# Phase C (second attention layer): the RMS scale moves out of the query input and into the clamp of the query L2 norm

A Trainium2 kernel in raw Bass, reviewed for correctness before it was run.

## The reference

~~~python
import numpy as np
import jax
import jax.numpy as jnp
def _softmax(x, axis=-1):
    return jax.nn.softmax(x, axis=axis)
def _gelu(x):
    return jax.nn.gelu(x, approximate=True)
def _silu(x):
    return jax.nn.silu(x)
def _sigmoid(x):
    return jax.nn.sigmoid(x)
def _layernorm(x, axis=-1, eps=1e-05):
    m = jnp.mean(x, axis=axis, keepdims=True)
    v = jnp.var(x, axis=axis, keepdims=True)
    return (x - m) / jnp.sqrt(v + eps)
def _scatter_add(tgt, idx, src, axis=0):
    return tgt.at[idx].add(src)
def _segment_sum(src, seg, n):
    return jax.ops.segment_sum(src, seg, n)
kernel_name = 'mk_xattn_seq_d2_seqx_r4_de43a6'
def setup_inputs(seed: int=0):
    np.random.seed(seed)
    _w = jnp.asarray
    def _rec_inputs():
        import jax
        import jax.numpy as jnp
        _rk = jax.random.key(seed)
        x = -0.0002928 + 1 * jax.random.normal(jax.random.fold_in(_rk, 1), (16, 128, 256), jnp.float32)
        _lenS = 128 - jax.random.randint(jax.random.fold_in(_rk, 7), (16,), 0, max(1, 128 // 4) + 1, jnp.int32)
        _lenS2 = 128 - jax.random.randint(jax.random.fold_in(_rk, 8), (16,), 0, max(1, 128 // 4) + 1, jnp.int32)
        _ctx_768P = jax.random.normal(jax.random.fold_in(_rk, 11), (16, 16, 192), jnp.float32)
        _ctx_768c = jax.random.dirichlet(jax.random.fold_in(_rk, 511), 0.3 * jnp.ones((16,), jnp.float32), (16, 128))
        _ctx_768t = jnp.einsum('bsk,bkd->bsd', _ctx_768c, _ctx_768P)
        _ctx_768t = _ctx_768t * jax.lax.rsqrt(jnp.mean(jnp.square(_ctx_768t)) + 1e-12) * 0.953939
        ctx_768 = 2.09791e-05 + 1.00001 * (_ctx_768t + 0.3 * jax.random.normal(jax.random.fold_in(_rk, 611), (16, 128, 192), jnp.float32))
        return (x, ctx_768)
    x, ctx_768 = _rec_inputs()
    def _L0_xattn_setup():
        import jax, jax.numpy as jnp
        import numpy as np
        DIM1, DIM2, H = (256, 192, 16)
        HID = 4 * DIM1
        EPS = 1e-05
        def layernorm(x, w, b):
            mu = jnp.mean(x, axis=-1, keepdims=True)
            var = jnp.mean((x - mu) ** 2, axis=-1, keepdims=True)
            return (x - mu) * jax.lax.rsqrt(var + EPS) * w + b
        key = jax.random.key(seed)
        ks = jax.random.split(key, 12)
        s1 = 1.0 / np.sqrt(DIM1)
        s2 = 1.0 / np.sqrt(DIM2)
        sh = 1.0 / np.sqrt(HID)
        return {'x': jax.random.normal(ks[0], (4, 256, DIM1), jnp.float32), 'y': jax.random.normal(ks[1], (4, 256, DIM2), jnp.float32), 'ln1_w': jnp.ones((DIM1,), jnp.float32), 'ln1_b': jnp.zeros((DIM1,), jnp.float32), 'ln2_w': jnp.ones((DIM2,), jnp.float32), 'ln2_b': jnp.zeros((DIM2,), jnp.float32), 'ln3_w': jnp.ones((DIM1,), jnp.float32), 'ln3_b': jnp.zeros((DIM1,), jnp.float32), 'Wq': jax.random.uniform(ks[2], (DIM1, DIM1), jnp.float32, -s1, s1), 'Wkv': jax.random.uniform(ks[3], (DIM2, 2 * DIM1), jnp.float32, -s2, s2), 'Wproj': jax.random.uniform(ks[4], (DIM1, DIM1), jnp.float32, -s1, s1), 'bproj': jnp.zeros((DIM1,), jnp.float32), 'W1': jax.random.uniform(ks[5], (DIM1, HID), jnp.float32, -s1, s1), 'b1': jnp.zeros((HID,), jnp.float32), 'W2': jax.random.uniform(ks[6], (HID, DIM1), jnp.float32, -sh, sh), 'b2': jnp.zeros((DIM1,), jnp.float32)}
    _L0_xattn_all = _L0_xattn_setup()
    _L0_xattn_in = {k: v for k, v in _L0_xattn_all.items() if k in ('ln1_w', 'ln1_b', 'ln2_w', 'ln2_b', 'ln3_w', 'ln3_b', 'Wq', 'Wkv', 'Wproj', 'bproj', 'W1', 'b1', 'W2', 'b2')}
    del _L0_xattn_all
    def _L1_xattn_setup():
        import jax, jax.numpy as jnp
        import numpy as np
        EPS_RMS = 1e-05
        EPS_L2 = 1e-12
        MAX_SEQ_LEN = 1024
        D_Q, D_KV, N_HEADS = (256, 192, 16)
        HEAD_DIM = D_Q // N_HEADS
        def _rope_tables(head_dim, max_len):
            inv_freq = 1.0 / 10000.0 ** (np.arange(0, head_dim, 2, dtype=np.float32) / head_dim)
            t = np.arange(max_len, dtype=np.float32)
            freqs = np.einsum('i,j->ij', t, inv_freq)
            emb = np.concatenate([freqs, freqs], axis=-1)
            return (jnp.asarray(np.cos(emb)), jnp.asarray(np.sin(emb)))
        def _rotate(x, cos, sin):
            T = x.shape[1]
            c = cos[:T][None, :, None, :]
            s = sin[:T][None, :, None, :]
            x1, x2 = jnp.split(x, 2, axis=-1)
            return x * c + jnp.concatenate([-x2, x1], axis=-1) * s
        key = jax.random.key(seed)
        ks = jax.random.split(key, 6)
        B, T_dec, T_enc = (4, 128, 512)
        x = jax.random.normal(ks[0], (B, T_dec, D_Q), dtype=jnp.float32)
        encoder_out = jax.random.normal(ks[1], (B, T_enc, D_KV), dtype=jnp.float32)
        sq = 1.0 / np.sqrt(D_Q)
        skv = 1.0 / np.sqrt(D_KV)
        norm_w = jnp.ones((D_Q,), dtype=jnp.float32)
        wq = jax.random.normal(ks[2], (D_Q, D_Q), dtype=jnp.float32) * sq
        wkv = jax.random.normal(ks[3], (D_KV, 2 * D_Q), dtype=jnp.float32) * skv
        wout = jax.random.normal(ks[4], (D_Q, D_Q), dtype=jnp.float32) * sq
        return {'x': x, 'encoder_out': encoder_out, 'norm_w': norm_w, 'wq': wq, 'wkv': wkv, 'wout': wout}
    _L1_xattn_all = _L1_xattn_setup()
    _L1_xattn_in = {k: v for k, v in _L1_xattn_all.items() if k in ('norm_w', 'wq', 'wkv', 'wout')}
    del _L1_xattn_all
    return {'x': x, 'ctx_768': ctx_768, 'L0_xattn_ln1_w': _L0_xattn_in['ln1_w'], 'L0_xattn_ln1_b': _L0_xattn_in['ln1_b'], 'L0_xattn_ln2_w': _L0_xattn_in['ln2_w'], 'L0_xattn_ln2_b': _L0_xattn_in['ln2_b'], 'L0_xattn_ln3_w': _L0_xattn_in['ln3_w'], 'L0_xattn_ln3_b': _L0_xattn_in['ln3_b'], 'L0_xattn_Wq': _L0_xattn_in['Wq'], 'L0_xattn_Wkv': _L0_xattn_in['Wkv'], 'L0_xattn_Wproj': _L0_xattn_in['Wproj'], 'L0_xattn_bproj': _L0_xattn_in['bproj'], 'L0_xattn_W1': _L0_xattn_in['W1'], 'L0_xattn_b1': _L0_xattn_in['b1'], 'L0_xattn_W2': _L0_xattn_in['W2'], 'L0_xattn_b2': _L0_xattn_in['b2'], 'L1_xattn_norm_w': _L1_xattn_in['norm_w'], 'L1_xattn_wq': _L1_xattn_in['wq'], 'L1_xattn_wkv': _L1_xattn_in['wkv'], 'L1_xattn_wout': _L1_xattn_in['wout']}
def reference(x, ctx_768, L0_xattn_ln1_w, L0_xattn_ln1_b, L0_xattn_ln2_w, L0_xattn_ln2_b, L0_xattn_ln3_w, L0_xattn_ln3_b, L0_xattn_Wq, L0_xattn_Wkv, L0_xattn_Wproj, L0_xattn_bproj, L0_xattn_W1, L0_xattn_b1, L0_xattn_W2, L0_xattn_b2, L1_xattn_norm_w, L1_xattn_wq, L1_xattn_wkv, L1_xattn_wout):
    import jax
    import jax.numpy as jnp
    def _L0_xattn_ref(x, y, ln1_w, ln1_b, ln2_w, ln2_b, ln3_w, ln3_b, Wq, Wkv, Wproj, bproj, W1, b1, W2, b2):
        import jax, jax.numpy as jnp
        import numpy as np
        DIM1, DIM2, H = (256, 192, 16)
        HID = 4 * DIM1
        EPS = 1e-05
        def layernorm(x, w, b):
            mu = jnp.mean(x, axis=-1, keepdims=True)
            var = jnp.mean((x - mu) ** 2, axis=-1, keepdims=True)
            return (x - mu) * jax.lax.rsqrt(var + EPS) * w + b
        B, N1, C1 = x.shape
        hd = C1 // H
        scale = hd ** (-0.5)
        xn = layernorm(x, ln1_w, ln1_b)
        yn = layernorm(y, ln2_w, ln2_b)
        q = (xn @ Wq).reshape(B, N1, H, hd).transpose(0, 2, 1, 3)
        kv = (yn @ Wkv).reshape(B, y.shape[1], 2, H, hd)
        k = kv[:, :, 0].transpose(0, 2, 1, 3)
        v = kv[:, :, 1].transpose(0, 2, 1, 3)
        attn = jax.nn.softmax(jnp.einsum('bhqd,bhkd->bhqk', q, k) * scale, axis=-1)
        o = jnp.einsum('bhqk,bhkd->bhqd', attn, v).transpose(0, 2, 1, 3).reshape(B, N1, C1)
        x = x + (o @ Wproj + bproj)
        h = jax.nn.gelu(layernorm(x, ln3_w, ln3_b) @ W1 + b1, approximate=False)
        x = x + (h @ W2 + b2)
        return x
    def _L1_xattn_ref(x, encoder_out, norm_w, wq, wkv, wout):
        import jax, jax.numpy as jnp
        import numpy as np
        EPS_RMS = 1e-05
        EPS_L2 = 1e-12
        MAX_SEQ_LEN = 1024
        D_Q, D_KV, N_HEADS = (256, 192, 16)
        HEAD_DIM = D_Q // N_HEADS
        def _rope_tables(head_dim, max_len):
            inv_freq = 1.0 / 10000.0 ** (np.arange(0, head_dim, 2, dtype=np.float32) / head_dim)
            t = np.arange(max_len, dtype=np.float32)
            freqs = np.einsum('i,j->ij', t, inv_freq)
            emb = np.concatenate([freqs, freqs], axis=-1)
            return (jnp.asarray(np.cos(emb)), jnp.asarray(np.sin(emb)))
        def _rotate(x, cos, sin):
            T = x.shape[1]
            c = cos[:T][None, :, None, :]
            s = sin[:T][None, :, None, :]
            x1, x2 = jnp.split(x, 2, axis=-1)
            return x * c + jnp.concatenate([-x2, x1], axis=-1) * s
        B, T_dec, _ = x.shape
        T_enc = encoder_out.shape[1]
        cos, sin = _rope_tables(HEAD_DIM, MAX_SEQ_LEN)
        residual = x
        xn = x * jax.lax.rsqrt(jnp.mean(x * x, axis=-1, keepdims=True) + EPS_RMS) * norm_w
        q = (xn @ wq).reshape(B, T_dec, N_HEADS, HEAD_DIM)
        kv = (encoder_out @ wkv).reshape(B, T_enc, 2, N_HEADS, HEAD_DIM)
        k, v = (kv[:, :, 0], kv[:, :, 1])
        q = _rotate(q, cos, sin)
        k = _rotate(k, cos, sin)
        q = q / jnp.maximum(jnp.linalg.norm(q, axis=-1, keepdims=True), EPS_L2)
        k = k / jnp.maximum(jnp.linalg.norm(k, axis=-1, keepdims=True), EPS_L2)
        scale = jnp.sqrt(jnp.float32(HEAD_DIM))
        logits = jnp.einsum('bqhd,bkhd->bhqk', q, k) * scale
        attn = jax.nn.softmax(logits, axis=-1)
        out = jnp.einsum('bhqk,bkhd->bqhd', attn, v).reshape(B, T_dec, D_Q)
        return residual + out @ wout
    x = _L0_xattn_ref(x, ctx_768, L0_xattn_ln1_w, L0_xattn_ln1_b, L0_xattn_ln2_w, L0_xattn_ln2_b, L0_xattn_ln3_w, L0_xattn_ln3_b, L0_xattn_Wq, L0_xattn_Wkv, L0_xattn_Wproj, L0_xattn_bproj, L0_xattn_W1, L0_xattn_b1, L0_xattn_W2, L0_xattn_b2)
    x = _L1_xattn_ref(x, ctx_768, L1_xattn_norm_w, L1_xattn_wq, L1_xattn_wkv, L1_xattn_wout)
    return x
_drawn_inputs = setup_inputs
def setup_inputs(seed=0):
    import zlib
    import numpy as np
    out = dict(_drawn_inputs(seed))
    spreads = {'L0_xattn_ln1_w': (1.0, 0.6),
     'L0_xattn_ln1_b': (0.0, 0.8),
     'L0_xattn_ln2_w': (1.0, 0.6),
     'L0_xattn_ln2_b': (0.0, 0.1),
     'L0_xattn_ln3_w': (1.0, 0.2),
     'L0_xattn_ln3_b': (0.0, 0.432),
     'L0_xattn_bproj': (0.0, 0.1),
     'L0_xattn_b1': (0.0, 0.294),
     'L0_xattn_b2': (0.0, 0.1),
     'L1_xattn_norm_w': (1.0, 0.6)}
    factors = {'L0_xattn_Wq': 3.159}
    for name, (base, spread) in spreads.items():
        noise = np.random.default_rng([zlib.crc32(name.encode()), seed]).standard_normal(out[name].shape)
        drawn = base * np.exp(spread * noise) if base else spread * noise
        out[name] = jnp.asarray(drawn.astype(out[name].dtype))
    for name, factor in factors.items():
        out[name] = (out[name] * factor).astype(out[name].dtype)
    return out
~~~

## The kernel before

This version passed the check below.

Parts that the change does not touch are left out, as marked.

~~~python
import concourse.bass as bass
from concourse import mybir
from contextlib import ExitStack
fp32 = mybir.dt.float32
fp32r = mybir.dt.float32r
ALU = mybir.AluOpType
ACT = mybir.ActivationFunctionType
AX = mybir.AxisListType
NB, TOK, C1, C2, H = 16, 128, 256, 192, 16
HD = C1 // H
HID = 4 * C1
KT = C1 // 128
C2B = C2 - 128
NG = 4
GH = H // NG
MH = 128 // HD
VW = HD + 1
HM = HID // 128
NP = NB // 2
EPS = 1e-5
EPS_L2 = 1e-12
STEPS_A = NB + 6
RING = 3
AHEAD = 4
WARM_EARLY, WARM_LATE = 14, 26
STEPS_C = NB + 7
LOADED = 16
HI_LO = ((0, 0), (0, 1), (1, 0))
QUARTERS = 4
# ... lines 30 to 33 left out
def wait(eng, sem, count):
    if not known(count) or count > 0:
        eng.wait_ge(sem, count)
def upto(tile):
    return min(tile, NB) if known(tile) else tile
def at(step, *numbers):
    for s in numbers:
        step(s // 2, s % 2)
def pipeline(eng, step, first, stop, peeled=6, behind=NB):
    at(step, *range(first, peeled))
    with eng.Fori(0, (behind - peeled) // 2) as i:
# ... lines 45 to 47 left out
def build(nc, x, ctx, ln1_w, ln1_b, ln2_w, ln2_b, ln3_w, ln3_b, Wq, Wkv, Wproj, bproj, W1, b1, W2, b2,
          norm_w, wq, wkv, wout, rope, halves, picks, out):
    es = ExitStack()
    with es:
        def sb(name, *shape, dtype=fp32):
            return es.enter_context(nc.sbuf_tensor(name, list(shape), dtype))
        def ps(name):
            return es.enter_context(nc.psum_tensor(name, [128, 512], fp32))
        def sem(name):
            return es.enter_context(nc.semaphore(name))
        ident = sb("ident", 128, 128)
        eps_t = sb("eps_t", 128, 2)
        minus_half = sb("minus_half", 128, 2 * H)
        x_all = sb("x_all", 128, NB, C1)
        ctx_in = sb("ctx_in", 128, AHEAD, 2 * 128)
        xn = sb("xn", 128, 2, C1)
        yn = sb("yn", 128, 2, 2 * 128)
        inT = sb("inT", 128, 2, 4, TOK)
        qkT = sb("qkT", 128, RING, 4, TOK)
        masked = sb("masked", 128, RING, 4, 2, TOK)
        pair = masked[:, :, 0:KT, :, :]
        vals = sb("vals", 128, 2, H, VW)
        rot_a, rot_b, rot_sq, qk_unit = (sb(n, 128, 512) for n in ("rot_a", "rot_b", "rot_sq", "qk_unit"))
        PT = sb("PT", 128, NG, 512)
        oT = sb("oT", 128, 512)
        on = sb("on", 128, C1)
# ... lines 74 to 108 left out
        halves_t = sb("halves_t", 128, 2)
        rope_t = sb("rope_t", 128, 2, HD)
        W1_hi, W1_lo = (sb(n, 128, KT, HID, dtype=fp32r) for n in ("W1_hi", "W1_lo"))
        W2_hi, W2_lo = (sb(n, 128, HM, C1, dtype=fp32r) for n in ("W2_hi", "W2_lo"))
        lnT_hi, lnT_lo = (sb(n, 128, KT, 2 * TOK, dtype=fp32r) for n in ("lnT_hi", "lnT_lo"))
        hT_hi, hT_lo = (sb(n, 128, HM, 2 * TOK, dtype=fp32r) for n in ("hT_hi", "hT_lo"))
        hT = W1_s[:, :, :].rearrange("p k (m n) -> p (k m) n", n=2 * TOK)
        b_xn = qk_unit[:, :].rearrange("p (j c) -> p j c", j=2)
        b_stats_t, b_mean_var = sb("b_stats_t", 128, 2, 6), sb("b_mean_var", 128, 2, 2)
        b_var_eps, b_rstd_t = sb("b_var_eps", 128, 2), sb("b_rstd_t", 128, 2)
        mean_sq = sb("mean_sq", 128, 2, 1)
        mean_sq_eps = sb("mean_sq_eps", 128, 2, 1)
        rms_inv = sb("rms_inv", 128, 2, 1)
        x_sq = W2_s[:, HM - 1, :]
        rot = W2_s[:, 0:4, :].rearrange("p (j k) n -> p j (k n)", j=2)
        norm_sq, norm_sq_min, norm_inv = (sb(n, 128, 2, 2 * H) for n in ("norm_sq", "norm_sq_min", "norm_inv"))
        banks_s = es.enter_context(nc.psum_tensor("banks_s", [128, 4, 512], fp32))
        bank_s = [banks_s[:, n, :] for n in range(4)]
        bank_o = ps("bank_o")
        bank_y = ps("bank_y")
        bank_t = ps("bank_t")
        bank_qk = ps("bank_qk")
        in_loaded = [sem(f"in_loaded{j}") for j in range(AHEAD)]
        w_att_loaded, w_out_loaded, w_mlp_loaded, w_b1_loaded = sem("w_att"), sem("w_out"), sem("w_mlp"), sem("w_b1")
        halves_loaded, w1_loaded, bproj_loaded, rope_loaded, act_warm = (
# ... lines 134 to 144 left out
        A, C = att_sems("a"), att_sems("c")
# ... lines 146 to 157 left out
        block = es.enter_context(nc.Block())
        def tile_of(t):
            return x_all[:, bass.ds(t, 1), :].rearrange("p b c -> p (b c)")
        def heads(ap, n=H):
# ... lines 162 to 175 left out
        def _(sp):
            def load_in(t, j, loaded):
                if loaded is in_loaded:
                    sp.dma_start(tile_of(t), x[bass.ds(t, 1)].rearrange("b p c -> p (b c)")).then_inc(loaded[j], LOADED)
                sp.dma_start(ctx_in[:, j, 0:C2], ctx[bass.ds(t, 1)].rearrange("b p c -> p (b c)")).then_inc(loaded[j], LOADED)
            load_in(0, 0, in_loaded)
# ... lines 182 to 195 left out
            for t in range(AHEAD, NB):
                sp.wait_ge(A["norm_done"], 2 * (t - AHEAD) + 2)
                load_in(t, t % AHEAD, in_loaded)
                if t == AHEAD:
# ... lines 200 to 204 left out
                elif t == AHEAD + 4:
# ... lines 206 to 208 left out
                    sp.dma_start(wkv_s[0:C2B, 1, :], wkv[128:C2, :]).then_inc(w_mlp_loaded, LOADED)
            def step_c(p, j):
                s = 2 * p + j
                if ok(s + 2):
                    sp.wait_ge(C["in_transposed"], s + 1)
                    load_in(s + 2, j, c_loaded)
                if ok(s - 7):
                    sp.wait_ge(C["res_ready"], s - 6)
                    sp.dma_start(out[bass.ds(s - 7, 1)].rearrange("b p c -> p (b c)"), y_out[:, 1 - j, :])\
                        .then_inc(c_stored[1 - j], LOADED)
            sp.wait_ge(A["norm_done"], 2 * NB)
            for j in range(2):
                load_in(j, j, c_loaded)
            pipeline(sp, step_c, 0, STEPS_C, peeled=8, behind=NB - 2)
            for j in range(2):
                sp.wait_ge(c_stored[j], NP * LOADED)
        @block.gpsimd
        def _(pool):
            nc.gpsimd.memset(ident[:, :], 0.0).then_inc(ident_ready, 1)
            nc.gpsimd.memset(minus_half[:, :], -0.5).then_inc(const_ready, 1)
            nc.gpsimd.memset(eps_t[:, :], EPS).then_inc(const_ready, 1)
            pool.wait_ge(ident_ready, 1)
            nc.gpsimd.affine_select(out=ident[:, :], in_=ident[:, :], compare_op=ALU.not_equal, fill=1.0, base=0,
                                    pattern=[[-1, 128]], channel_multiplier=1).then_inc(ident_ready, 1)
            nc.gpsimd.memset(vals[:, :, :, :], 1.0).then_inc(ones_ready, 1)
            def inverse_std(t):
                if ok(t):
                    j = t % 2
                    pool.wait_ge(A["stats_ready"], 2 * t + 2)
                    nc.gpsimd.tensor_tensor(var_eps[:, j, :], mean_var[:, j, 1:4:2], eps_t[:, :], ALU.add)\
                        .then_inc(A["var_ready"], 1)
                    pool.wait_ge(A["var_ready"], t + 1)
                    nc.gpsimd.tensor_tensor(rstd[:, j, :], var_eps[:, j, :], minus_half[:, 0:2], ALU.pow)\
                        .then_inc(A["rstd_ready"], 1)
            def residual_bias(t):
                if ok(t):
                    pool.wait_ge(a_centred, 2 * t + 1)
                    if t == 0:
                        pool.wait_ge(bproj_loaded, LOADED)
                    nc.gpsimd.tensor_tensor(tile_of(t), tile_of(t), bproj_row[:, :], ALU.add)\
                        .then_inc(A["bias_added"], 1)
            def masked_pool(t):
                if ok(t):
                    r = t % RING
                    pool.wait_ge(a_qk_ready, t + 1)
                    wait(pool, a_shifted, t - 2)
                    for half in (1,):
                        ones = halves_t[:, half:half + 1].unsqueeze(2).broadcast_to([128, 4, TOK])
                        nc.gpsimd.tensor_tensor(masked[:, r, :, half, :], qkT[:, r, :, :], ones, ALU.mult).then_inc(a_masked_pool, 1)
            def step_a(s):
                inverse_std(s)
                residual_bias(s)
                masked_pool(s - 1)
            pool.wait_ge(const_ready, 2)
            inverse_std(0)
            inverse_std(1)
            pool.wait_ge(halves_loaded, 2 * LOADED)
            residual_bias(0)
            inverse_std(2)
            masked_pool(0)
            residual_bias(1)
            residual_bias(2)
            inverse_std(3)
            masked_pool(1)
            residual_bias(3)
            masked_pool(2)
# ... lines 275 to 277 left out
            def inverse_std_b(p):
                pool.wait_ge(b_stats, 2 * p + 2)
                nc.gpsimd.tensor_tensor(b_var_eps[:, :], b_mean_var[:, :, 1], eps_t[:, :], ALU.add).then_inc(b_var, 1)
                pool.wait_ge(b_var, p + 1)
                nc.gpsimd.tensor_tensor(b_rstd_t[:, :], b_var_eps[:, :], minus_half[:, 0:2], ALU.pow).then_inc(b_rstd, 1)
            def residual_bias_b(p):
                pool.wait_ge(b_norm, 2 * p + 2)
                for j in range(2):
                    nc.gpsimd.tensor_tensor(tile_of(2 * p + j), tile_of(2 * p + j), b2_row[:, :], ALU.add).then_inc(b_bias, 1)
            for s in range(5, NB + 1):
                step_a(s)
                if s == 8:
                    pool.wait_ge(w_mlp_loaded, 5 * LOADED)
                if 8 <= s < 12:
                    nc.gpsimd.tensor_copy(W2_hi[:, part(s - 8), :], W2_s[:, part(s - 8), :]).then_inc(w2_hi_done, 1)
                if 12 <= s < NB:
                    u = s - 12
                    pool.wait_ge(w2_hi_done, u + 1)
                    nc.gpsimd.tensor_tensor(W2_lo[:, part(u), :], W2_s[:, part(u), :], W2_hi[:, part(u), :].bitcast(fp32),
                                            ALU.subtract).then_inc(w2_lo_done, 1)
                if s == 12:
                    inverse_std_b(0)
                elif s == NB - 1:
                    residual_bias_b(0)
            inverse_std_b(1)
            pool.wait_ge(b_bias, 2)
            residual_bias_b(1)
            with pool.Fori(0, NP - 2) as i:
                inverse_std_b(i + 2)
                residual_bias_b(i + 2)
            def rms(t, j):
                if ok(t):
                    pool.wait_ge(C["stats_ready"], t + 1)
                    nc.gpsimd.tensor_tensor(mean_sq_eps[:, j, :], mean_sq[:, j, :], eps_t[:, 0:1], ALU.add)\
                        .then_inc(C["var_ready"], 1)
                    pool.wait_ge(C["var_ready"], t + 1)
                    nc.gpsimd.tensor_tensor(rms_inv[:, j, :], mean_sq_eps[:, j, :], minus_half[:, 0:1], ALU.pow)\
                        .then_inc(C["rstd_ready"], 1)
            def head_norms(t, j):
                if ok(t):
                    pool.wait_ge(c_norm_min, t + 1)
                    nc.gpsimd.tensor_tensor(norm_inv[:, j, :], norm_sq_min[:, j, :], minus_half[:, :], ALU.pow)\
                        .then_inc(c_norm_inv, 1)
            def step_c(p, j):
                s = 2 * p + j
                rms(s, j)
                head_norms(s - 2, j)
            pipeline(pool, step_c, 0, STEPS_C, peeled=8)
        @block.scalar
        def _(act):
            for n, v in enumerate((ln1_w, ln1_b)):
                act.dma_start(row_1[:, C1 * n:C1 * n + C1], v.unsqueeze(0)).then_inc(ln_rows_loaded, LOADED)
            for n, v in enumerate((ln2_w, ln2_b)):
                act.dma_start(row_2[:, C2 * n:C2 * n + C2], v.unsqueeze(0)).then_inc(ln_rows_loaded, LOADED)
            act.wait_ge(const_ready, 2)
            nc.scalar.activation(wait_carrier[:, :], minus_half[:, 0:1], ACT.Exp).then_inc(act_warm, 1)
            def inputs_T(t):
                if ok(t):
                    act.wait_ge(A["in_transposed"], t + 1)
                    wait(act, A["v_mm"], t - 1)
                    nc.scalar.activation(inT[:, t % 2, :, :], bank_t[:, :].rearrange("p (a b) -> p a b", a=4), ACT.Copy)\
                        .then_inc(A["inT_ready"], 1)
            def queries_keys_T(t):
                if ok(t):
                    act.wait_ge(A["qk_mm"], t + 1)
                    wait(act, a_shifted, t - 2)
                    nc.scalar.activation(qkT[:, t % RING, :, :], bank_qk[:, :].rearrange("p (a b) -> p a b", a=4), ACT.Copy)\
# ... lines 345 to 367 left out
            def out_T(t):
                if ok(t):
                    act.wait_ge(A["av"], t + 1)
                    wait(act, A["o_back"], t)
                    nc.scalar.activation(oT[:, :], bank_t[:, :], ACT.Copy).then_inc(A["oT_ready"], 1)
            def on_T(t):
                if ok(t):
# ... lines 375 to 437 left out
            def gelu_first(u):
# ... lines 439 to 443 left out
                nc.scalar.activation(hT_hi[:, part(u), :], hT[:, part(u), :], ACT.Copy).then_inc(b_hT_hi, 1)
            def gelu_b(p, later, parts=range(4), bank=None):
                for u in parts:
                    c = 4 * p + u + 1
# ... lines 448 to 460 left out
            gelu_b(0, False, [1], bank_qk)
            out_T(NB - 1)
            gelu_b(0, False, [2])
            on_T(NB - 1)
            gelu_b(0, False, [3])
            lnT_b(1, True)
            with act.Fori(0, NP - 3) as i:
                gelu_b(i + 1, True)
                lnT_b(i + 2, True)
            def mean_square(t, j):
                if ok(t):
                    wait(act, C["stats_ready"], t)
                    nc.scalar.activation(x_sq[:, :], tile_of(t), ACT.Square, scale=C1 ** -0.5, accum_out=mean_sq[:, j, :])\
                        .then_inc(C["stats_ready"], 1)
            def inputs_hi(t, j):
                if ok(t):
                    act.wait_ge(C["in_transposed"], t + 1)
                    wait(act, C["v_mm"], t - 1)
                    nc.scalar.activation(inT_r[:, j, 0, :, :], bank_t[:, :].rearrange("p (a b) -> p a b", a=4), ACT.Copy)\
                        .then_inc(c_inT_hi, 1)
            def squares(t, j):
                if ok(t):
                    act.wait_ge(c_rot, t + 1)
                    wait(act, c_norm_sq, t)
                    nc.scalar.activation(rot_sq[:, :], rot[:, j, :], ACT.Square).then_inc(c_rot_sq, 1)
            def values_c(t, j):
                if ok(t):
                    act.wait_ge(C["v_mm"], t + 1)
                    wait(act, C["av"], t - 1)
                    nc.scalar.activation(vals[:, j, :, 0:HD], heads(bank_t[:, 0:C1]), ACT.Copy).then_inc(C["v_ready"], 1)
            def units_out(t, j):
                if ok(t):
                    act.wait_ge(c_turned, t + 1)
                    wait(act, C["scores"], NG * (t - 1))
                    for half in range(2):
                        nc.scalar.activation(pair[:, j, :, half, :], bank_o[:, 0:C1].rearrange("p (a b) -> p a b", a=KT),
                                             ACT.Copy, scale=halves_t[:, half:half + 1]).then_inc(c_unit_T, 1)
                    nc.scalar.activation(qkT[:, j, KT:, :], bank_o[:, C1:].rearrange("p (a b) -> p a b", a=KT), ACT.Copy)\
                        .then_inc(c_unit_T, 1)
# ... lines 500 to 511 left out
            def out_hi(t):
                if ok(t):
                    act.wait_ge(C["on_transposed"], t + 1)
                    wait(act, C["proj_mm"], t)
                    nc.scalar.activation(onT_r[:, 0, :, :], bank_o[:, 0:C1].rearrange("p (a b) -> p a b", a=KT), ACT.Copy)\
                        .then_inc(C["onT_ready"], 1)
            def step_c(p, j):
                s = 2 * p + j
                mean_square(s, j)
# ... lines 521 to 526 left out
                out_T_c(s - 4)
            act.wait_ge(b_x, 2)
            mean_square(0, 0)
            mean_square(1, 1)
# ... lines 531 to 545 left out
        def _(pe):
# ... lines 547 to 552 left out
            def inputs_a(t):
                if ok(t):
                    j = t % 2
                    pe.wait_ge(A["norm_done"], 2 * t + 2)
                    wait(pe, A["oT_ready"], t - 3)
                    for k in range(KT):
                        nc.tensor.transpose(bank_t[:, 128 * k:128 * k + 128], xn[:, j, 128 * k:128 * k + 128], ident[:, :])
                    for k in range(2):
                        last = nc.tensor.transpose(bank_t[:, 256 + 128 * k:384 + 128 * k], yn[:, j, 128 * k:128 * k + 128], ident[:, :])
                    last.then_inc(A["in_transposed"], 1)
            def queries_keys_a(t):
                if ok(t):
# ... lines 565 to 599 left out
            def maxima_a(t, bank=bank_qk):
                if ok(t):
                    pe.wait_ge(a_max_lo, t + 1)
                    if bank is bank_qk:
                        pe.wait_ge(a_qk_ready, upto(t + 3))
                    elif bank is bank_y:
                        pe.wait_ge(bank_zeroed, 1)
# ... lines 607 to 611 left out
            def shifted_a(t):
                if ok(t):
                    pe.wait_ge(a_maxed, 2 * upto(t + 2))
                    wait(pe, A["exped"], 2 * t)
                    score_terms(t, KT, 0, False)
# ... lines 617 to 622 left out
            def weighted_a(t):
                if ok(t):
                    pe.wait_ge(A["v_ready"], t + 1)
                    pe.wait_ge(A["exped"], 2 * t + 2)
                    if ok(t + 1):
                        pe.wait_ge(A["inT_ready"], upto(t + 4))
                    if t > NB - 4:
                        pe.wait_ge(b_lnT_lo, 1)
# ... lines 631 to 725 left out
            for s in range(5, NB):
                step_a(s)
            def up_b(p, later, parts=range(4), bank=None):
                for u in parts:
                    if u == 0:
# ... lines 731 to 740 left out
            def down_b(p, later, both=(range(0, 3), range(3, 4))):
                for parts in both:
                    for j, bank in enumerate((bank_o, bank_y)):
                        if later and parts[0] == 0:
                            pe.wait_ge(b_x, 2 * p + j - 1)
                        for u in parts:
                            if j == 0:
# ... lines 748 to 792 left out
            pe.wait_ge(A["oT_ready"], NB)
            turn_b(1)
            pe.wait_ge(w2_lo_done, 4)
            pe.wait_ge(A["on_ready"], NB)
            pe.wait_ge(A["res_ready"], NB)
            down_b(0, False)
            with pe.Fori(0, NP - 3) as i:
                up_b(i + 1, True)
                turn_b(i + 2)
                down_b(i + 1, True)
            def inputs_c(t, j, nth):
                if ok(t):
                    pe.wait_ge(C["norm_done"], t + 1)
                    pe.wait_ge(c_loaded[j], LOADED * (nth + 1))
                    wait(pe, C["v_ready"], t - 1)
                    for k in range(KT):
                        nc.tensor.transpose(bank_t[:, 128 * k:128 * k + 128], xn[:, j, 128 * k:128 * k + 128], ident[:, :])
                    for k in range(2):
                        last = nc.tensor.transpose(bank_t[:, 256 + 128 * k:384 + 128 * k], ctx_in[:, j, 128 * k:128 * k + 128], ident[:, :])
                    last.then_inc(C["in_transposed"], 1)
            def queries_keys(t, j):
                if ok(t):
                    pe.wait_ge(c_inT_lo, t + 1)
                    wait(pe, c_rope, 2 * t)
                    wait(pe, C["res_ready"], t - 5)
                    split_mm(bank_qk[:, 0:C1], inT_r[:, j, :, 0:2, :], wq_r[:, :, :, :])
                    split_mm(bank_qk[:, C1:], inT_r[:, j, :, 2:4, :], wkv_r[:, :, :, 0:C1]).then_inc(C["qk_mm"], 1)
            def values_c(t, j):
                if ok(t):
                    pe.wait_ge(c_inT_lo, upto(t + 2))
                    if not ok(t + 1):
                        pe.wait_ge(C["v_ready"], t)
                    split_mm(bank_t[:, 0:C1], inT_r[:, j, :, 2:4, :], wkv_r[:, :, :, C1:]).then_inc(C["v_mm"], 1)
            def units_T(t):
                if ok(t):
# ... lines 828 to 857 left out
            def normed_c(t):
                if ok(t):
                    pe.wait_ge(C["on_ready"], t + 1)
                    pe.wait_ge(c_unit_T, 3 * upto(t + 3))
                    wait(pe, c_onT_lo, t)
                    for k in range(KT):
                        last = nc.tensor.transpose(bank_o[:, 128 * k:128 * k + 128], on[:, 128 * k:128 * k + 128], ident[:, :])
                    last.then_inc(C["on_transposed"], 1)
            def project_c(t):
                if ok(t):
                    pe.wait_ge(c_onT_lo, t + 1)
                    pe.wait_ge(c_rope, 2 * upto(t + 6))
                    wait(pe, C["res_ready"], t)
                    split_mm(bank_qk[:, 0:C1], onT_r[:, :, :, :], wout_r[:, :, :, :]).then_inc(C["proj_mm"], 1)
            def step_c(p, j):
                s = 2 * p + j
                back_c(s - 5)
# ... lines 875 to 894 left out
            values_c(0, 0)
            up_b(NP - 1, True, [3])
            inputs_c(2, 0, 1)
            queries_keys(1, 1)
            down_b(NP - 1, True)
            queries_keys(2, 0)
            pe.wait_ge(b_x, NB)
            pe.wait_ge(b_gelu, 4 * NP)
            units_T(0)
            values_c(1, 1)
            inputs_c(3, 1, 1)
            scores(0, 0)
            pipeline(pe, step_c, 4, STEPS_C, peeled=8)
        @block.vector
        def _(dve):
            v = nc.vector
            v.memset(yn[:, :, C2:], 0.0).then_inc(a_padded, 1)
            v.memset(max_cols[:, :, :, :], 0.0).then_inc(a_padded, 1)
            v.memset(Wkv_s[C2B:, 1, :], 0.0).then_inc(w_padded, 1)
            v.memset(bank_y[:, :], 0.0).then_inc(bank_zeroed, 1)
            v.memset(ctx_in[:, :, C2:], 0.0).then_inc(c_padded, 1)
            v.memset(wkv_r[C2B:, :, 1, :].bitcast(fp32), 0.0).then_inc(c_padded, 1)
            def w1_split(u):
                if u == 0:
                    dve.wait_ge(w1_loaded, LOADED)
# ... lines 920 to 923 left out
            def stats_b(p):
                for j in range(2):
                    v.bn_stats(b_stats_t[:, j, :], tile_of(2 * p + j)).then_inc(b_stats_raw, 1)
                dve.wait_ge(b_stats_raw, 2 * p + 2)
                v.tensor_copy(wait_carrier[:, :], b_stats_t[:, 0, 0:1])
                for j in range(2):
                    v.bn_aggr(b_mean_var[:, j, :], b_stats_t[:, j, :]).then_inc(b_stats, 1)
            def normalise_b(p, later):
# ... lines 932 to 934 left out
                for j in range(2):
                    v.scalar_tensor_tensor(b_xn[:, j, :], tile_of(2 * p + j), b_mean_var[:, j, 0:1], ln3_rows[:, 0, :],
                                           ALU.subtract, ALU.mult).then_inc(b_centred, 1)
                dve.wait_ge(b_rstd, p + 1)
                for j in range(2):
                    dve.wait_ge(b_centred, 2 * p + j + 1)
                    v.scalar_tensor_tensor(b_xn[:, j, :], b_xn[:, j, :], b_rstd_t[:, j:j + 1], ln3_rows[:, 1, :],
                                           ALU.mult, ALU.add).then_inc(b_norm, 1)
            def split_lnT(p):
                dve.wait_ge(b_lnT_hi, p + 1)
                v.tensor_tensor(lnT_lo[:, :, :], bank_t[:, :].rearrange("p (a b) -> p a b", a=KT), lnT_hi[:, :, :].bitcast(fp32),
                                ALU.subtract).then_inc(b_lnT_lo, 1)
            def statistics(t):
                if ok(t):
                    j = t % 2
                    dve.wait_ge(in_loaded[t % AHEAD], 2 * LOADED * (t // AHEAD + 1))
                    v.bn_stats(stats[:, j, 0:6], tile_of(t)).then_inc(A["stats_raw"], 1)
                    v.bn_stats(stats[:, j, 6:12], ctx_in[:, t % AHEAD, 0:C2]).then_inc(A["stats_raw"], 1)
                    dve.wait_ge(A["stats_raw"], 2 * t + 1)
# ... lines 954 to 956 left out
            def normalise(t):
                if ok(t):
                    j = t % 2
                    dve.wait_ge(A["stats_ready"], 2 * t + 2)
                    wait(dve, A["in_transposed"], t - 1)
                    v.scalar_tensor_tensor(xn[:, j, :], tile_of(t), mean_var[:, j, 0:1], ln1_rows[:, 0, :],
                                           ALU.subtract, ALU.mult).then_inc(a_centred, 1)
                    v.scalar_tensor_tensor(yn[:, j, 0:C2], ctx_in[:, t % AHEAD, 0:C2], mean_var[:, j, 2:3], ln2_rows[:, 0, :],
                                           ALU.subtract, ALU.mult).then_inc(a_centred, 1)
                    dve.wait_ge(A["rstd_ready"], t + 1)
                    dve.wait_ge(a_centred, 2 * t + 1)
                    v.scalar_tensor_tensor(xn[:, j, :], xn[:, j, :], rstd[:, j, 0:1], ln1_rows[:, 1, :],
                                           ALU.mult, ALU.add).then_inc(A["norm_done"], 1)
                    dve.wait_ge(a_centred, 2 * t + 2)
                    v.scalar_tensor_tensor(yn[:, j, 0:C2], yn[:, j, 0:C2], rstd[:, j, 1:2], ln2_rows[:, 1, :],
                                           ALU.mult, ALU.add).then_inc(A["norm_done"], 1)
            def maxima(t):
                if ok(t):
# ... lines 975 to 977 left out
                    for h in range(2):
                        v.tensor_reduce(row_max[:, 8 * h:8 * h + 8],
                                        banks_s[:, 2 * h:2 * h + 2, :].rearrange("p n (r k) -> p (n r) k", k=TOK),
                                        AX.X, ALU.max).then_inc(a_maxed, 1)
                    by_quarter = row_max[:, :].rearrange("p (g r) -> p g r", g=QUARTERS)
                    dve.wait_ge(a_maxed, 2 * t + 2)
# ... lines 984 to 997 left out
            def residual_a(t):
                if ok(t):
                    dve.wait_ge(A["proj_mm"], t + 1)
                    dve.wait_ge(A["bias_added"], t + 1)
                    v.tensor_tensor(tile_of(t), tile_of(t), bank_y[:, 0:C1], ALU.add).then_inc(A["res_ready"], 1)
            def step_a(s, stats=statistics, norm=normalise):
                stats(s)
# ... lines 1005 to 1052 left out
            def res_b(p):
                for j, bank in enumerate((bank_o, bank_y)):
                    dve.wait_ge(b_w2, 2 * p + j + 1)
                    dve.wait_ge(b_bias, 2 * p + j + 1)
                    v.tensor_tensor(tile_of(2 * p + j), tile_of(2 * p + j), bank[:, 0:C1], ALU.add).then_inc(b_x, 1)
            def split_hT(p, parts=range(4)):
                for u in parts:
# ... lines 1060 to 1077 left out
            for k in range(KT):
                scale = norm_cols[:, k:k + 1]
                hi, lo, w = by_tile(wq_r[:, 0, k, :]), by_tile(wq_r[:, 1, k, :]), by_quad(wq_s[:, k, :])
                v.tensor_scalar(hi, w, scale, None, ALU.mult).then_inc(wc_hi, 1)
                dve.wait_ge(wc_hi, k + 1)
                for t in range(KT):
                    v.scalar_tensor_tensor(lo[:, :, t, :], w[:, :, t, :], scale, hi[:, :, t, :].bitcast(fp32),
                                           ALU.mult, ALU.subtract).then_inc(wc_lo, 1)
            split(wout_r[:, 0], wout_r[:, 1], wout_s[:, :, :], 3)
            with dve.Fori(0, NP - 3) as i:
                pair_b(i + 1)
                res_b(i + 1)
            for k, r in enumerate((128, C2B)):
                split(by_tile(wkv_r[0:r, 0, k, 0:C1]), by_tile(wkv_r[0:r, 1, k, 0:C1]), by_quad(wkv_s[0:r, k, 0:C1]), 4 + 2 * k)
                split(wkv_r[0:r, 0, k, C1:], wkv_r[0:r, 1, k, C1:], wkv_s[0:r, k, C1:], 5 + 2 * k)
            pair_b(NP - 2)
            def normalise_c(t, j):
                if ok(t):
                    dve.wait_ge(C["rstd_ready"], t + 1)
                    wait(dve, C["in_transposed"], t)
                    v.tensor_scalar(xn[:, j, :], tile_of(t), rms_inv[:, j, 0:1], None, ALU.mult).then_inc(C["norm_done"], 1)
            def inputs_lo(t, j):
                if ok(t):
                    dve.wait_ge(c_inT_hi, t + 1)
                    v.tensor_tensor(inT_r[:, j, 1, :, :], bank_t[:, :].rearrange("p (a b) -> p a b", a=4),
                                    inT_r[:, j, 0, :, :].bitcast(fp32), ALU.subtract).then_inc(c_inT_lo, 1)
            def turns(t):
                if ok(t):
                    dve.wait_ge(C["qk_mm"], t + 1)
                    cos = rope_t[:, 0, :].unsqueeze(1).broadcast_to([128, 2 * H, HD])
                    sin = rope_t[:, 1, :].rearrange("p (s d) -> p s d", s=2).unsqueeze(1).broadcast_to([128, 2 * H, 2, HD // 2])
                    swapped = bank_qk[:, :].rearrange("p (h s d) -> p h s d", s=2, d=HD // 2)[:, :, ::-1, :]
                    v.tensor_tensor(heads(rot_a[:, :], 2 * H), heads(bank_qk[:, :], 2 * H), cos, ALU.mult).then_inc(c_rope, 1)
                    v.tensor_tensor(rot_b[:, :].rearrange("p (h s d) -> p h s d", s=2, d=HD // 2), swapped, sin, ALU.mult)\
                        .then_inc(c_rope, 1)
            def turned(t, j):
                if ok(t):
                    dve.wait_ge(c_rope, 2 * t + 2)
                    v.tensor_tensor(rot[:, j, :], rot_a[:, :], rot_b[:, :], ALU.add).then_inc(c_rot, 1)
            def square_sums(t, j):
                if ok(t):
                    dve.wait_ge(c_rot_sq, t + 1)
                    v.tensor_reduce(norm_sq[:, j, :], heads(rot_sq[:, :], 2 * H), AX.X, ALU.add).then_inc(c_norm_sq, 1)
                    dve.wait_ge(c_norm_sq, t + 1)
                    v.tensor_scalar(norm_sq_min[:, j, :], norm_sq[:, j, :], EPS_L2 ** 2, None, ALU.max).then_inc(c_norm_min, 1)
            def units(t, j):
                if ok(t):
                    dve.wait_ge(c_norm_inv, t + 1)
                    wait(dve, c_turned, t)
                    v.tensor_tensor(heads(qk_unit[:, :], 2 * H), heads(rot[:, j, :], 2 * H),
                                    each(norm_inv[:, j, :], 2 * H, HD), ALU.mult).then_inc(c_unit, 1)
            def heads_out(t):
                if ok(t):
                    o = bank_y[:, :].rearrange("p (h d) -> p h d", h=H)
                    dve.wait_ge(C["o_back"], t + 1)
                    v.reciprocal(row_sums_inv[:, :], o[:, :, HD]).then_inc(C["recip"], 1)
                    dve.wait_ge(C["recip"], t + 1)
# ... lines 1135 to 1141 left out
                                    onT_r[:, 0, :, :].bitcast(fp32), ALU.subtract).then_inc(c_onT_lo, 1)
            def residual_c(t, j, nth):
                if ok(t):
                    dve.wait_ge(C["proj_mm"], t + 1)
                    wait(dve, c_stored[j], LOADED * nth)
                    v.tensor_tensor(y_out[:, j, :], tile_of(t), bank_qk[:, 0:C1], ALU.add).then_inc(C["res_ready"], 1)
            def step_c(p, j):
                s = 2 * p + j
                residual_c(s - 7, 1 - j, p - 3 if j else p - 4)
                units(s - 3, 1 - j)
                out_lo(s - 6)
                heads_out(s - 5)
                normalise_c(s, j)
                turns(s - 1)
                turned(s - 1, 1 - j)
                square_sums(s - 1, 1 - j)
                inputs_lo(s, j)
            dve.wait_ge(b_T, NP)
            normalise_c(0, 0)
            inputs_lo(0, 0)
            res_b(NP - 2)
            normalise_c(1, 1)
            turns(0)
            split_hT(NP - 1, [0])
            inputs_lo(1, 1)
            turned(0, 0)
            split_hT(NP - 1, [1])
            square_sums(0, 0)
            normalise_c(2, 0)
            split_hT(NP - 1, [2, 3])
            inputs_lo(2, 0)
            turns(1)
            turned(1, 1)
            square_sums(1, 1)
            res_b(NP - 1)
            dve.wait_ge(b_x, NB)
            pipeline(dve, step_c, 3, STEPS_C, peeled=10)
_INS = ['x', 'ctx_768', 'L0_xattn_ln1_w', 'L0_xattn_ln1_b', 'L0_xattn_ln2_w', 'L0_xattn_ln2_b', 'L0_xattn_ln3_w',
        'L0_xattn_ln3_b', 'L0_xattn_Wq', 'L0_xattn_Wkv', 'L0_xattn_Wproj', 'L0_xattn_bproj', 'L0_xattn_W1',
        'L0_xattn_b1', 'L0_xattn_W2', 'L0_xattn_b2', 'L1_xattn_norm_w', 'L1_xattn_wq', 'L1_xattn_wkv', 'L1_xattn_wout']
def kernel(**inputs):
# ... lines 1183 to 1187 left out
    for name in _INS:
        a = np.ascontiguousarray(inputs[name])
        arrays[f"in_{name}"] = a
        args.append(nc.dram_tensor(f"in_{name}", a.shape, mybir.dt.from_np(a.dtype), kind="ExternalInput").ap())
# ... lines 1192 to 1196 left out
    args.append(nc.dram_tensor("in_rope", rope.shape, fp32, kind="ExternalInput").ap())
    halves = np.repeat(np.tile(np.eye(2, dtype=np.float32), (4, 1)), HD, 0)
    arrays["in_halves"] = halves
    args.append(nc.dram_tensor("in_halves", halves.shape, fp32, kind="ExternalInput").ap())
# ... lines 1201 to 1203 left out
    args.append(nc.dram_tensor("in_picks", picks.shape, fp32, kind="ExternalInput").ap())
    out = nc.dram_tensor("out_0", (NB, TOK, C1), fp32, kind="ExternalOutput").ap()
# ... lines 1206 to 1209 left out
~~~

## The change

Queries are L2-normalised after the projection, so a positive per-row RMS factor cancels everywhere except in the epsilon clamp. The change drops `normalise_c`, lets the TensorEngine transpose the raw rows of `x_all`, and clamps the squared query norm at `EPS_L2**2 * (mean(x^2) + EPS)`. The ScalarEngine's `Square` carries the `EPS_L2` factor and GpSimd adds `clamp_eps`. This removes one VectorEngine pass and one GpSimd power per tile, and takes the RMS chain off the critical path. The TensorEngine's phase C steps are unrolled.

~~~diff
--- before.py
+++ after.py
@@ -57,8 +57,9 @@
             return es.enter_context(nc.semaphore(name))
         ident = sb("ident", 128, 128)
         eps_t = sb("eps_t", 128, 2)
         minus_half = sb("minus_half", 128, 2 * H)
+        clamp_eps = sb("clamp_eps", 128, 1)
         x_all = sb("x_all", 128, NB, C1)
         ctx_in = sb("ctx_in", 128, AHEAD, 2 * 128)
         xn = sb("xn", 128, 2, C1)
         yn = sb("yn", 128, 2, 2 * 128)
@@ -117,9 +118,8 @@
         b_stats_t, b_mean_var = sb("b_stats_t", 128, 2, 6), sb("b_mean_var", 128, 2, 2)
         b_var_eps, b_rstd_t = sb("b_var_eps", 128, 2), sb("b_rstd_t", 128, 2)
         mean_sq = sb("mean_sq", 128, 2, 1)
         mean_sq_eps = sb("mean_sq_eps", 128, 2, 1)
-        rms_inv = sb("rms_inv", 128, 2, 1)
         x_sq = W2_s[:, HM - 1, :]
         rot = W2_s[:, 0:4, :].rearrange("p (j k) n -> p j (k n)", j=2)
         norm_sq, norm_sq_min, norm_inv = (sb(n, 128, 2, 2 * H) for n in ("norm_sq", "norm_sq_min", "norm_inv"))
         banks_s = es.enter_context(nc.psum_tensor("banks_s", [128, 4, 512], fp32))
@@ -226,8 +226,9 @@
         def _(pool):
             nc.gpsimd.memset(ident[:, :], 0.0).then_inc(ident_ready, 1)
             nc.gpsimd.memset(minus_half[:, :], -0.5).then_inc(const_ready, 1)
             nc.gpsimd.memset(eps_t[:, :], EPS).then_inc(const_ready, 1)
+            nc.gpsimd.memset(clamp_eps[:, :], EPS * EPS_L2 ** 2).then_inc(const_ready, 1)
             pool.wait_ge(ident_ready, 1)
             nc.gpsimd.affine_select(out=ident[:, :], in_=ident[:, :], compare_op=ALU.not_equal, fill=1.0, base=0,
                                     pattern=[[-1, 128]], channel_multiplier=1).then_inc(ident_ready, 1)
             nc.gpsimd.memset(vals[:, :, :, :], 1.0).then_inc(ones_ready, 1)
@@ -258,9 +259,9 @@
             def step_a(s):
                 inverse_std(s)
                 residual_bias(s)
                 masked_pool(s - 1)
-            pool.wait_ge(const_ready, 2)
+            pool.wait_ge(const_ready, 3)
             inverse_std(0)
             inverse_std(1)
             pool.wait_ge(halves_loaded, 2 * LOADED)
             residual_bias(0)
@@ -307,16 +308,13 @@
                 residual_bias_b(i + 2)
             def rms(t, j):
                 if ok(t):
                     pool.wait_ge(C["stats_ready"], t + 1)
-                    nc.gpsimd.tensor_tensor(mean_sq_eps[:, j, :], mean_sq[:, j, :], eps_t[:, 0:1], ALU.add)\
+                    nc.gpsimd.tensor_tensor(mean_sq_eps[:, j, :], mean_sq[:, j, :], clamp_eps[:, :], ALU.add)\
                         .then_inc(C["var_ready"], 1)
-                    pool.wait_ge(C["var_ready"], t + 1)
-                    nc.gpsimd.tensor_tensor(rms_inv[:, j, :], mean_sq_eps[:, j, :], minus_half[:, 0:1], ALU.pow)\
-                        .then_inc(C["rstd_ready"], 1)
             def head_norms(t, j):
                 if ok(t):
-                    pool.wait_ge(c_norm_min, t + 1)
+                    pool.wait_ge(c_norm_min, 2 * t + 2)
                     nc.gpsimd.tensor_tensor(norm_inv[:, j, :], norm_sq_min[:, j, :], minus_half[:, :], ALU.pow)\
                         .then_inc(c_norm_inv, 1)
             def step_c(p, j):
                 s = 2 * p + j
@@ -328,9 +326,9 @@
             for n, v in enumerate((ln1_w, ln1_b)):
                 act.dma_start(row_1[:, C1 * n:C1 * n + C1], v.unsqueeze(0)).then_inc(ln_rows_loaded, LOADED)
             for n, v in enumerate((ln2_w, ln2_b)):
                 act.dma_start(row_2[:, C2 * n:C2 * n + C2], v.unsqueeze(0)).then_inc(ln_rows_loaded, LOADED)
-            act.wait_ge(const_ready, 2)
+            act.wait_ge(const_ready, 3)
             nc.scalar.activation(wait_carrier[:, :], minus_half[:, 0:1], ACT.Exp).then_inc(act_warm, 1)
             def inputs_T(t):
                 if ok(t):
                     act.wait_ge(A["in_transposed"], t + 1)
@@ -469,9 +467,9 @@
                 lnT_b(i + 2, True)
             def mean_square(t, j):
                 if ok(t):
                     wait(act, C["stats_ready"], t)
-                    nc.scalar.activation(x_sq[:, :], tile_of(t), ACT.Square, scale=C1 ** -0.5, accum_out=mean_sq[:, j, :])\
+                    nc.scalar.activation(x_sq[:, :], tile_of(t), ACT.Square, scale=EPS_L2 * C1 ** -0.5, accum_out=mean_sq[:, j, :])\
                         .then_inc(C["stats_ready"], 1)
             def inputs_hi(t, j):
                 if ok(t):
                     act.wait_ge(C["in_transposed"], t + 1)
@@ -801,13 +799,13 @@
                 turn_b(i + 2)
                 down_b(i + 1, True)
             def inputs_c(t, j, nth):
                 if ok(t):
-                    pe.wait_ge(C["norm_done"], t + 1)
+                    pe.wait_ge(b_x, upto(t + 1))
                     pe.wait_ge(c_loaded[j], LOADED * (nth + 1))
                     wait(pe, C["v_ready"], t - 1)
                     for k in range(KT):
-                        nc.tensor.transpose(bank_t[:, 128 * k:128 * k + 128], xn[:, j, 128 * k:128 * k + 128], ident[:, :])
+                        nc.tensor.transpose(bank_t[:, 128 * k:128 * k + 128], tile_of(t)[:, 128 * k:128 * k + 128], ident[:, :])
                     for k in range(2):
                         last = nc.tensor.transpose(bank_t[:, 256 + 128 * k:384 + 128 * k], ctx_in[:, j, 128 * k:128 * k + 128], ident[:, :])
                     last.then_inc(C["in_transposed"], 1)
             def queries_keys(t, j):
@@ -903,9 +901,9 @@
             units_T(0)
             values_c(1, 1)
             inputs_c(3, 1, 1)
             scores(0, 0)
-            pipeline(pe, step_c, 4, STEPS_C, peeled=8)
+            at(step_c, *range(4, STEPS_C))
         @block.vector
         def _(dve):
             v = nc.vector
             v.memset(yn[:, :, C2:], 0.0).then_inc(a_padded, 1)
@@ -1090,13 +1088,8 @@
             for k, r in enumerate((128, C2B)):
                 split(by_tile(wkv_r[0:r, 0, k, 0:C1]), by_tile(wkv_r[0:r, 1, k, 0:C1]), by_quad(wkv_s[0:r, k, 0:C1]), 4 + 2 * k)
                 split(wkv_r[0:r, 0, k, C1:], wkv_r[0:r, 1, k, C1:], wkv_s[0:r, k, C1:], 5 + 2 * k)
             pair_b(NP - 2)
-            def normalise_c(t, j):
-                if ok(t):
-                    dve.wait_ge(C["rstd_ready"], t + 1)
-                    wait(dve, C["in_transposed"], t)
-                    v.tensor_scalar(xn[:, j, :], tile_of(t), rms_inv[:, j, 0:1], None, ALU.mult).then_inc(C["norm_done"], 1)
             def inputs_lo(t, j):
                 if ok(t):
                     dve.wait_ge(c_inT_hi, t + 1)
                     v.tensor_tensor(inT_r[:, j, 1, :, :], bank_t[:, :].rearrange("p (a b) -> p a b", a=4),
@@ -1118,9 +1111,12 @@
                 if ok(t):
                     dve.wait_ge(c_rot_sq, t + 1)
                     v.tensor_reduce(norm_sq[:, j, :], heads(rot_sq[:, :], 2 * H), AX.X, ALU.add).then_inc(c_norm_sq, 1)
                     dve.wait_ge(c_norm_sq, t + 1)
-                    v.tensor_scalar(norm_sq_min[:, j, :], norm_sq[:, j, :], EPS_L2 ** 2, None, ALU.max).then_inc(c_norm_min, 1)
+                    v.tensor_scalar(norm_sq_min[:, j, H:], norm_sq[:, j, H:], EPS_L2 ** 2, None, ALU.max).then_inc(c_norm_min, 1)
+                    dve.wait_ge(C["var_ready"], t + 1)
+                    v.tensor_scalar(norm_sq_min[:, j, 0:H], norm_sq[:, j, 0:H], mean_sq_eps[:, j, 0:1], None, ALU.max)\
+                        .then_inc(c_norm_min, 1)
             def units(t, j):
                 if ok(t):
                     dve.wait_ge(c_norm_inv, t + 1)
                     wait(dve, c_turned, t)
@@ -1150,25 +1146,21 @@
                 residual_c(s - 7, 1 - j, p - 3 if j else p - 4)
                 units(s - 3, 1 - j)
                 out_lo(s - 6)
                 heads_out(s - 5)
-                normalise_c(s, j)
                 turns(s - 1)
                 turned(s - 1, 1 - j)
                 square_sums(s - 1, 1 - j)
                 inputs_lo(s, j)
             dve.wait_ge(b_T, NP)
-            normalise_c(0, 0)
             inputs_lo(0, 0)
             res_b(NP - 2)
-            normalise_c(1, 1)
             turns(0)
             split_hT(NP - 1, [0])
             inputs_lo(1, 1)
             turned(0, 0)
             split_hT(NP - 1, [1])
             square_sums(0, 0)
-            normalise_c(2, 0)
             split_hT(NP - 1, [2, 3])
             inputs_lo(2, 0)
             turns(1)
             turned(1, 1)
~~~

## The check

The check is the build for the chip, then a run in the instruction-level simulator with its race detector on. The run must end, and the outputs must be finite and agree with the reference within bounds. The ways it can end:

A. it passes
B. a data race: two accesses to the same memory (SBUF, PSUM or DRAM) that nothing orders, a PSUM bank conflict among them
C. a semaphore race: a wait that different increments can meet, or an increment or clear that is not ordered with a wait and can change what the wait sees
D. deadlock or hang: instructions wait on each other for ever, whether the build finds the cycle, the simulator stops, or the run times out
E. NaN or inf turns up in an output or on the way
F. wrong values: finite, but they differ from the reference by more than the check allows
G. a read of memory that was never written or still holds another tile's data, or an access out of bounds
H. the build refuses the kernel: no space, an operand or instruction that the hardware rules do not allow, or a check of the builder such as low-precision accumulation
I. the chip stops the program with an error

## The review, before the run

**Algebra and range.** `norm_w` is folded into `wq_r` through `norm_cols`, so q changes only by a positive factor per row. max(‖q'‖², 1e-24·(mean+1e-5)) is the exact equivalent clamp. The smallest constant is 1e-29, a normal fp32. Queries occupy columns 0:H of `norm_sq`, and keys keep the old clamp. Safe.

**Counts.**
- `const_ready` now has three increments, and both visible waits ask for 3.
- `c_norm_min` rises by two per tile, and `head_norms` waits for `2 * t + 2`.
- `var_ready` rises once per tile, and `square_sums(t)` waits for `t + 1`.
- `C["rstd_ready"]` and `C["norm_done"]` lose their producers, and the visible waiters go too. No cycle appears, because the new waits are weaker than the old ones.

**Inputs of the transposes.** `pe.wait_ge(b_x, upto(t + 1))` covers the final write of tile t, since `res_b` runs in tile order. `x_all` is not written afterwards. Shapes and dtypes match, and `at(step_c, *range(4, STEPS_C))` covers the same steps as the old pipeline.

**Reuse of `mean_sq_eps`, two slots.** Previously GpSimd alone wrote and read it. Now GpSimd writes it in `rms(t)` and the VectorEngine reads it in `square_sums(t)`: `v.tensor_scalar(norm_sq_min[:, j, 0:H], ..., mean_sq_eps[:, j, 0:1], ...)`. So `rms(s)` must follow the read by `square_sums(s - 2)`, which means `c_norm_min >= 2s - 2`.
- GpSimd's last relevant wait before `rms(s)` is `head_norms(s - 3)` in the previous step, which proves only `c_norm_min >= 2s - 4`. For s = 6 it has seen 8, while the read of tile 4 signals 10.
- `rms(s)` itself waits for `stats_ready >= s + 1`, from `mean_square(s)`, the first operation of the ScalarEngine's step s.
- `mean_square(s)` waits only for its own predecessor.
- The ScalarEngine cannot run `squares(s - 1)` before `mean_square(s)`. In the old kernel the VectorEngine ran `normalise_c(s)` before `turned(s - 1)`, so that order would have deadlocked. `squares(s - 2)` precedes the read in question.
- The preceding step's `out_T_c(s - 5)` and output work depend on VectorEngine work no later than `turns(s - 2)`, which is ahead of `square_sums(s - 2)`.

Nothing therefore orders the read of slot j with its overwrite two tiles later. The value at stake is a clamp near 1e-24, so the result would hardly change, but the accesses are unordered.

**Reuse of `mean_sq`.** `mean_square(t)` overwrites what `rms(t - 2)` reads. In the old code `in_transposed` depended on `norm_done`, and through it on `rms`; now it does not. In steady state `units_out(s - 4)` still covers it, because `head_norms(s - 4)` follows `rms(s - 2)` on GpSimd. At the start it does not: `head_norms(0)` comes after `rms(2)`, which itself waits for `mean_square(2)`. Tiles 2 and 3 look unprotected.

**`bank_t` at the entry to phase C.** The old `norm_done >= 1` came after the VectorEngine's last `split_lnT` read of `bank_t`. `norm_done >= 2` came after `inputs_lo(0)`. The replacement `b_x >= 1` and `b_x >= 2` were satisfied long before, and `wait(pe, C["v_ready"], t - 1)` emits nothing for t = 0 and 1. Ordering now rests on the hidden prologue. The Trainium skill's PSUM page says that overlapping access to one bank and quadrant is not arbitrated, so software must order it. From tile 2 on, `values_c(t - 2)` and `v_ready` cover the bank.

**Least trust.** The removed `normalise_c` was also the hand-off for several buffers, and no back-pressure replaced it. `mean_sq_eps` is the clearest case.

A 6%, B 86%, C 2%, D 2%, E 0.5%, F 2%, G 0.5%, H 0.7%, I 0.3%

Forecast: B

## The result

The version failed with a data race.

~~~text
RaceCondition: Single-core race (core 0)
WRITE(mean_sq) without proper synchronization with prior op READ(mean_sq) which is Pool instruction #116, but this WRITE is only synchronized with Pool instructions through #113.
Prior Instruction I-423 :  PL TensorTensor wait:S[c_stats_ready]>=1 out=[dt.float32@mean_sq_eps_set:[[2, 128], [1, 1]]] in=[dt.float32@mean_sq_set:[[2, 128], [1, 1]], dt.float32@clamp_eps_set:[[1, 128], [1, 1]]] op=AluOpType.add  update:S[c_var_ready]++1
Current Instruction I-1001 : ACT Activation wait:S[c_stats_ready]>=2 out=[dt.float32@W2_s_set+1792:[[2048, 128], [1, 256]], dt.float32@mean_sq_set:[[2, 128], [1, 1]]] in=[dt.float32@x_all_set+512:[[4096, 128], [1, 256]], 0, 0.0000000000000625, 0] func=ActivationFunctionType.Square  update:S[c_stats_ready]++1
~~~

## The repair

A later version passed the same check. Against the failing version:

~~~diff
--- before.py
+++ after.py
@@ -303,18 +303,19 @@
             inverse_std_b(1)
             pool.wait_ge(b_bias, 2)
             residual_bias_b(1)
             with pool.Fori(0, NP - 2) as i:
                 inverse_std_b(i + 2)
                 residual_bias_b(i + 2)
             def rms(t, j):
                 if ok(t):
                     pool.wait_ge(C["stats_ready"], t + 1)
+                    wait(pool, c_norm_min, 2 * t - 2)
                     nc.gpsimd.tensor_tensor(mean_sq_eps[:, j, :], mean_sq[:, j, :], clamp_eps[:, :], ALU.add)\
                         .then_inc(C["var_ready"], 1)
             def head_norms(t, j):
                 if ok(t):
                     pool.wait_ge(c_norm_min, 2 * t + 2)
                     nc.gpsimd.tensor_tensor(norm_inv[:, j, :], norm_sq_min[:, j, :], minus_half[:, :], ALU.pow)\
                         .then_inc(c_norm_inv, 1)
             def step_c(p, j):
                 s = 2 * p + j
@@ -462,18 +463,19 @@
             on_T(NB - 1)
             gelu_b(0, False, [3])
             lnT_b(1, True)
             with act.Fori(0, NP - 3) as i:
                 gelu_b(i + 1, True)
                 lnT_b(i + 2, True)
             def mean_square(t, j):
                 if ok(t):
                     wait(act, C["stats_ready"], t)
+                    wait(act, C["var_ready"], t - 1)
                     nc.scalar.activation(x_sq[:, :], tile_of(t), ACT.Square, scale=EPS_L2 * C1 ** -0.5, accum_out=mean_sq[:, j, :])\
                         .then_inc(C["stats_ready"], 1)
             def inputs_hi(t, j):
                 if ok(t):
                     act.wait_ge(C["in_transposed"], t + 1)
                     wait(act, C["v_mm"], t - 1)
                     nc.scalar.activation(inT_r[:, j, 0, :, :], bank_t[:, :].rearrange("p (a b) -> p a b", a=4), ACT.Copy)\
                         .then_inc(c_inT_hi, 1)
             def squares(t, j):
~~~

## Which parts matter

Each of these was run through the same check:

- only the part of the repair at lines 312 to 312 (from `nc.gpsimd.tensor_tensor(mean_sq_eps[:, j, :], mean_sq[:, j, :], clamp_`) of the failing version: failed with a data race, as before
- only the part of the repair at lines 471 to 471 (from `nc.scalar.activation(x_sq[:, :], tile_of(t), ACT.Square, scale=EPS_L2 `) of the failing version: failed with a data race ("RaceCondition: Single-core race (core 0) / READ(mean_sq_eps) without proper synchronization with prior op WRITE(mean_sq_eps) which is Pool instruction #118, but this READ is only synchronized with Pool instructions through #116. / Prior Instruction I-427 :  PL TensorTensor wait:S[c_stats_ready]>=3 out=[dt.float32@mean_sq_eps_set:[[2, 128], [1, 1]]] in=[dt.float32@mean_sq_set:[[2, 128], [1, 1]], dt.float32@clamp_eps_set:[[1, 128], [1, 1]]] op=AluOpType.add  update:S[c_var_ready]++1")

## Why

**The fault.** `mean_sq` and `mean_sq_eps` each have two slots, chosen by `j`, and tile t + 2 reuses tile t's slot. The change removed the chain that had held the ScalarEngine back between uses of `mean_sq`. It also gave `mean_sq_eps`, which GpSimd alone had written and read, a reader on the VectorEngine. It added no wait for either reuse.

Before the change, `rms(t)` ended in `rstd_ready` and `normalise_c(t)` waited for it. `inputs_c(t)` waited for `C["norm_done"]` and `inputs_hi(t)` for `C["in_transposed"]`. A ScalarEngine instruction after `inputs_hi(0)` therefore knew that `rms(0)` had finished. Now `inputs_c` waits for `pe.wait_ge(b_x, upto(t + 1))`, which says nothing about `rms`.

`mean_square` itself has only `wait(act, C["stats_ready"], t)`. The ScalarEngine raises that semaphore itself, so it gives no information about GpSimd.

**The message.** I-1001 reads `x_all_set+512`. At 256 elements per tile that is tile 2, and its wait for `c_stats_ready` >= 2 agrees. It is `mean_square(2)`, writing slot 0 of `mean_sq`.

I-423 waits for `c_stats_ready` >= 1, so it is `rms(0)`, the reader of tile 0's value in that slot. It is Pool instruction #116, while the write is ordered only behind #113. Nothing makes the write wait for the read.

**The repair.** Both lines are needed.

- `wait(act, C["var_ready"], t - 1)` covers `mean_sq`. `rms(t - 2)` brings `var_ready` to t - 1, so `mean_square(2)` now waits for 1, the completion of `rms(0)`. The run with only the other part failed as before, so the reported race needs this line.
- `wait(pool, c_norm_min, 2 * t - 2)` covers `mean_sq_eps`. `square_sums(t - 2)` brings `c_norm_min` to 2(t - 2) + 2 = 2t - 2, and its second increment comes from the instruction that reads `mean_sq_eps`.

With the `var_ready` wait alone, the check moved on to a second race. I-427 waits for `c_stats_ready` >= 3, so it is `rms(2)`, Pool #118, writing slot 0 of `mean_sq_eps`. The read is not printed. It is ordered through #116, which the first message gives as `rms(0)`, so it fits `square_sums(0)` after its wait for `var_ready` >= 1.

In that run the overwrite came before the read in the order the checker reports. VectorE would then have taken tile 2's clamp for tile 0.

Both waits order the real accesses by the completion of the reading instruction. They cure the two races and do not merely silence the checker.

**What could stay.** The repaired version keeps `clamp_eps`, the `const_ready` counts of 3, the scaled `Square`, the raw-row transposes, the `b_x` wait, the split clamp and the unrolled TensorEngine steps, and it passes.

**Not settled.** The place of `mean_square(2)` among the ScalarEngine's prologue lines is left out, so the old chain's exact end there is inferred. The runs do not show whether later tiles were also unordered, because the check stops at the first race. No run shows whether output values were affected.

## On a chip

The race would be real on a chip: the Trainium skill's architecture page ("Trainium Architecture — The Big Picture") says the engines synchronise only through semaphores and calls unsynchronised access to one memory a hazard. GpSimd could take tile 2's mean for tile 0, or VectorE tile 2's clamp. By the code, that value matters only where a squared query norm is below the larger of the two tiles' clamps, each 1e-24 times the sum of the row's mean square and 1e-5, so the output would probably not show it; this was not run.

## The review in hindsight

The letter and the mechanism were right. The deciding step was to ask what back-pressure `normalise_c` had supplied: "In the old code `in_transposed` depended on `norm_done`, and through it on `rms`; now it does not." With "Tiles 2 and 3 look unprotected" the review named the very pair the tool reported, `mean_square(2)` against `rms(0)`. The other finding, on `mean_sq_eps`, was confirmed by the run with only the `var_ready` wait.

The ranking did not match the order in which the races surfaced. "`mean_sq_eps` is the clearest case" put the second race to surface ahead of the first. It was argued at s = 6, whereas the reported instance was at the start of the phase, `rms(2)` against `square_sums(0)`. Following the first reuse of each slot in program order, `mean_square(2)` before `rms(2)`, would have put `mean_sq` first.

The doubt about `bank_t` at the entry was not borne out: the repair adds nothing there and passes. The review had said that this rested on the hidden prologue.

## What to carry to other kernels

When a stage is removed, list every buffer whose reuse was ordered through that stage's semaphore, not only the data it passed on, and every buffer whose reader moved to another engine. For each multi-slot buffer, find the wait by which the writer of tile t + slots knows that the reader of tile t is done; a wait on a semaphore that only the writer's own engine raises says nothing by itself about a reader on another engine. Check the first reuse separately from the steady state, because pipeline waits that cover later tiles may not exist yet. After one race is fixed, look along the same chain for the next: here two buffers needed one wait each.
